# A change to a kernel

A Trainium2 kernel in raw Bass. Each change is traced through the code before it is run; then its result is given, and at the end why.

## The inputs

From the reference program:

~~~python
kernel_name = 'mk_vit_tower_postln_d1_tok_img256_r4_55465c'
~~~

The reference program's inputs, by name, type and shape:

~~~text
x: float32 [4, 1, 1024, 64]
L0_tok_d_gamma_batched: float32 [1024, 1024]
L0_tok_Wq: float32 [64, 64]
L0_tok_bq: float32 [64]
L0_tok_Wk: float32 [64, 64]
L0_tok_bk: float32 [64]
L0_tok_Wv: float32 [64, 64]
L0_tok_bv: float32 [64]
L0_tok_Wo: float32 [64, 64]
L0_tok_bo: float32 [64]
L0_tok_prelu_a: float32 []
L0_attn_W_in: float32 [64, 256]
L0_attn_b_in: float32 [256]
L0_attn_W_conv: float32 [128, 128]
L0_attn_b_conv: float32 [128]
L0_attn_A_log: float32 [128, 16]
L0_attn_W_bc: float32 [128, 32]
L0_attn_b_bc: float32 [32]
L0_attn_W_dt: float32 [128, 128]
L0_attn_b_dt: float32 [128]
L0_attn_W_out: float32 [128, 64]
L0_attn_b_out: float32 [64]
L0_ffn_route_id: int32 [64]
L0_ffn_Wi: float32 [128, 64]
L0_ffn_bi: float32 [128]
L0_ffn_Wr: float32 [2, 16, 128, 128]
L0_ffn_br: float32 [2, 16, 128]
L0_ffn_Ws: float32 [2, 1, 128, 128]
L0_ffn_bs: float32 [2, 1, 128]
L0_ffn_Wo: float32 [64, 128]
L0_ffn_bo: float32 [64]
~~~

## The kernel

This version passes the check below. Parts that the changes do not touch are left out, as marked.

~~~python
from contextlib import ExitStack
import concourse.bass as bass
from concourse import mybir
F32 = mybir.dt.float32
BF16 = mybir.dt.bfloat16
I32 = mybir.dt.int32
ALU = mybir.AluOpType
ACT = mybir.ActivationFunctionType
AX = mybir.AxisListType
P = 128
IMAGES = 4
T = 1024
D = 64
INNER = 128
STATES = 16
HID = 128
EXPERTS = 16
LAYERS = 2
HALF = T // 2
TILES = T // P
GROUPS = 64
GROUPS_IMG = GROUPS // IMAGES
# ... lines 23 to 38 stand in the diff
PACK_COLS = 0
# ... lines 40 to 45 stand in the diff
            return ctx.enter_context(nc.sbuf_tensor(name, shape, dt))
        def ps(name, shape):
            return ctx.enter_context(nc.psum_tensor(name, shape, F32))
        def sem(name):
            return ctx.enter_context(nc.semaphore(name))
        pack = sb("pack", [P, PACK_COLS])
        gam = sb("gam", [P, TILES, T])
        expert_w = sb("expert_w", [P, LAYERS, EXPERTS + 1, HID])
# ... lines 54 to 59 stand in the diff
        onehot = sb("onehot", [EXPERTS, GROUPS])
        route_ok = sb("route_ok", [1, 2, GROUPS])
# ... lines 62 to 72 stand in the diff
        hT = sb("hT", [P, 2, HALF])
        bc = mixed[:, 0, :]
        xc = mixed[:, 1, :]
        gate = sb("gate", [P, 2, T])
        bc3 = sb("bc3", [P, 2, T], BF16)
        delta = sb("delta", [P, 2, T])
        u = sb("u", [P, 2, T])
        decay = sb("decay", [P, 2, T])
        ub = sb("ub", [P, 2, T])
        h = sb("h", [P, 3, T])
        c_row = sb("c_row", [P, 4, T])
        hc = sb("hc", [P, 2, T])
        y_t = sb("y_t", [P, T])
        h1T = y_t[0:D, :]
        ln_x = sb("ln_x", [P, HALF])
        ln_q = sb("ln_q", [P, HALF])
        h1 = sb("h1", [P, HALF])
        h1b = sb("h1b", [P, HALF])
        f = sb("f", [P, T])
        yg = f
        res = ln_q
        acc_y = ps("acc_y", [P, T])
        b_row = ps("b_row", [P, T])
        work = ps("work", [P, T])
        acc_r = ps("acc_r", [P, HALF])
        tail = ps("tail", [P, HALF])
        c_dram = nc.dram_tensor("c_dram", (IMAGES, STATES, T), F32, kind="Internal").ap()
        def const(name, rows=P, row0=0):
            at, cols = PACK_AT[name]
# ... lines 102 to 108 stand in the diff
        s_rw = sem("expert_weights_loaded")
# ... lines 110 to 116 stand in the diff
        s_gb = sem("group_bias_ready")
        s_ws = sem("shared_weights_ready")
        s_cw = sem("combined_weights_ready")
        s_gw = [sem(f"group_weights_loaded_{g}") for g in range(2)]
        work_full = sem("work_full")
        work_read = sem("work_read")
        tail_full = sem("tail_full")
        tail_read = sem("tail_read")
        v_full = sem("v_full")
        v_ready = sem("v_ready")
        gv_done = sem("mixed_used")
        prelu_part = sem("prelu_parts")
        h_ready = sem("h_ready")
        conv_ready = sem("conv_ready")
        gate_ready = sem("gate_ready")
        bc_hi = sem("bc_high_ready")
        bc_rest = sem("bc_rest_ready")
        bc_mid = sem("bc_middle_ready")
        bc_rest2 = sem("bc_rest2_ready")
        bc_split = sem("bc_split_ready")
        c_stored = sem("c_stored")
        sp_step = sem("softplus_steps")
        delta_ready = sem("delta_ready")
        u_ready = sem("u_ready")
        b_ready = sem("b_row_ready")
        decay_ready = sem("decay_ready")
# ... lines 143 to 151 left out
        ln_var = sem("ln_variance")
        ln_std = sem("ln_variance_eps")
        ln_log = sem("ln_log_steps")
# ... lines 155 to 161 stand in the diff
            head = p + 1 if p + 1 < IMAGES else None
            scan = p if 0 <= p < IMAGES else None
            last = p - 1 if p >= 1 else None
            return head, scan, last, STEPS * p + n
        def work_use(image, use):
            return WORK_USES * image + use
        def tail_use(image, use):
            return TAIL_SETUP + TAIL_USES * image + use
        def bcast(ap, shape):
            return ap.unsqueeze(2).broadcast_to(shape)
        block = ctx.enter_context(nc.Block())
        @block.sync
        def _(sp):
            sp.dma_start(x_in[0:D, :], xT[0]).then_inc(s_x, 16)
            sp.dma_start(gam[:, 0, :], gammaT[0:P, :]).then_inc(s_gam[0], 16)
            for j in range(1, TILES):
                sp.dma_start(gam[:, j, :], gammaT[j * P:(j + 1) * P, :]).then_inc(s_gam[j], 16)
            sp.dma_start(expert_w[:, :, 0:EXPERTS, :], routed_w).then_inc(s_rw, 16)
            def load_c(k):
                b, n = k // STEPS, k % STEPS
                if n == 0:
                    sp.wait_ge(c_stored, 16 * (b + 1))
                if k >= 4:
                    sp.wait_ge(hc_ready, k - 3)
                sp.dma_start(c_row[:, k % 4, :], c_dram[b, n, :].partition_broadcast(P)).then_inc(c_loaded[k % 4], 16)
            def load_group(b, g):
                if b >= 1:
                    sp.wait_ge(tail_full, tail_use(b - 1, USE_L2 + g // 8) + 1)
                e = sp.value_load(route_x[0:1, GROUPS_IMG * b + g:GROUPS_IMG * b + g + 1],
                                  min_val=0, max_val=EXPERTS)
                sp.dma_start(group_w[:, g, :, :].unsqueeze(2), expert_w[:, :, bass.ds(e, 1), :])\
                    .then_inc(s_gw[g // 8], 16)
# ... lines 194 to 205 stand in the diff
                            load_c(ahead)
                    if last is not None and n < 8:
                        if last == 0 and n == 0:
                            sp.wait_ge(s_rt, 5)
                            sp.wait_ge(s_cw, 3)
                        load_group(last, 2 * n)
                        load_group(last, 2 * n + 1)
                    if last is not None and n == 15:
                        sp.wait_ge(ln_out, 2 * last + 2)
                        sp.dma_start(out[last].rearrange("(c t) d -> t c d", t=P),
                                     res[:, :].rearrange("p (c d) -> p c d", d=D)).then_inc(stored, 16)
            sp.wait_ge(stored, 16 * IMAGES)
# ... lines 218 to 234 stand in the diff
                    pe.wait_ge(bc_split, b + 1)
                    if b == 0:
                        pe.wait_ge(s_sel, 1)
                if k:
                    pe.wait_ge(ub_ready, k)
                for i in range(2):
                    mm = nc.tensor.matmul(b_row[:, i * HALF:(i + 1) * HALF], sel[:, n, :],
                                          bc3[:, b % 2, i * HALF:(i + 1) * HALF], start=True, stop=True)
                mm.then_inc(b_ready, 1)
            def states_out(k):
                b, n = k // STEPS, k % STEPS
# ... lines 246 to 248 left out
                for c in range(TILES):
                    mm = nc.tensor.matmul(acc_y[:, c * P:(c + 1) * P], hc[:, k % 2, c * P:(c + 1) * P], ident,
                                          start=(n == 0 and c % 4 == 0), stop=(n == STATES - 1), is_transpose=True,
                                          skip_group_check=True)
                mm.then_inc(hc_used, 1)
            def head_part(b, n):
# ... lines 255 to 285 stand in the diff
                        mm = nc.tensor.matmul(acc_r[D * i:D * i + D, :], v_sb[:, j, :],
# ... lines 287 to 311 stand in the diff
                        begin_tail(b, USE_YT + i)
                        if i == 0:
                            pe.wait_ge(y_read, b + 1)
                        for c in range(4 * i, 4 * i + 4):
                            mm = nc.tensor.transpose(tail[:, (c % 4) * P:(c % 4 + 1) * P], y_t[:, c * P:(c + 1) * P], ident)
                        mm.then_inc(tail_full, 1)
                if n == 3:
                    begin_tail(b, USE_OUT1)
                    for c in range(TILES):
                        lo, at = D * (c // 4), (c % 4) * P
                        nc.tensor.matmul(tail[:, c * D:(c + 1) * D], yg[:, c * P:(c + 1) * P], const("w_out"),
                                         start=True, stop=False)
                        mm = nc.tensor.matmul(tail[:, c * D:(c + 1) * D], hT[:, b % 2, at:at + P],
                                              ident[:, lo:lo + D], start=False, stop=True)
                    mm.then_inc(tail_full, 1)
                if n == 8:
                    for i in range(2):
                        begin_tail(b, USE_H1 + i)
                        pe.wait_ge(ln_out, 2 * b + 1)
                        for c in range(4 * i, 4 * i + 4):
                            mm = nc.tensor.transpose(tail[0:D, (c % 4) * P:(c % 4 + 1) * P], h1[:, c * D:(c + 1) * D], ident)
                        mm.then_inc(tail_full, 1)
                if n == 9:
                    for i in range(2):
                        begin_tail(b, USE_F0 + i)
                        nc.tensor.matmul(tail[:, :], const("w_i", D), h1T[:, i * HALF:(i + 1) * HALF],
                                         start=True, stop=True).then_inc(tail_full, 1)
                if n in (10, 11):
                    layer = n - 10
                    for i in range(2):
# ... lines 342 to 356 stand in the diff
                    mm.then_inc(tail_full, 1)
# ... lines 358 to 365 stand in the diff
                        head_part(head, n)
                    if last is not None:
                        last_part(last, n)
                    if p == -1 and n == 13:
                        pe.wait_ge(s_rt, 2)
                        pe.wait_ge(tail_read, 1)
                        for layer in range(LAYERS):
                            mm = nc.tensor.matmul(tail[:, layer * GROUPS:(layer + 1) * GROUPS],
                                                  const("b_r", EXPERTS)[:, layer * HID:(layer + 1) * HID],
                                                  onehot[:, :], start=True, stop=True)
# ... lines 376 to 382 stand in the diff
            def decay_of(k):
                b, n = k // STEPS, k % STEPS
                if n == 0:
                    act.wait_ge(delta_ready, b + 1)
                    if b == 0:
                        act.wait_ge(s_na, 1)
                if k >= 2:
                    act.wait_ge(scan_done, k - 1)
# ... lines 391 to 438 stand in the diff
                    nc.scalar.activation(bc3[D:P, b % 2, :], qT[D:P, :], ACT.Copy).then_inc(bc_mid, 1)
                    act.wait_ge(bc_rest2, b + 1)
                    nc.scalar.activation(bc3[96:P, b % 2, :], qT[96:P, :], ACT.Copy).then_inc(bc_split, 1)
            def last_part(b, n):
                if n == 1:
                    act.wait_ge(hc_used, STEPS * (b + 1))
                    nc.scalar.activation(y_t[:, :], acc_y[:, :], ACT.Copy).then_inc(y_read, 1)
                if n in (6, 14):
# ... lines 447 to 450 left out
                    nc.scalar.activation(ln_s[:, 3, :], ln_s[:, 3, :], ACT.Exp, scale=-0.5).then_inc(ln_log, 1)
                if n == 8:
                    for i in range(2):
                        act.wait_ge(tail_full, tail_use(b, USE_H1 + i) + 1)
                        nc.scalar.activation(h1T[:, i * HALF:(i + 1) * HALF], tail[0:D, :], ACT.Copy)\
                            .then_inc(tail_read, 1)
                if n == 9:
                    for i in range(2):
                        act.wait_ge(tail_full, tail_use(b, USE_F0 + i) + 1)
                        nc.scalar.activation(f[:, i * HALF:(i + 1) * HALF], tail[:, :], ACT.Relu, bias=const("b_i"))\
                            .then_inc(tail_read, 1)
# ... lines 462 to 475 stand in the diff
                        last_part(last, n)
        @block.gpsimd
        def _(pool):
            nc.gpsimd.memset(sel[:, :, :], 0.0).then_inc(s_sel0, 1)
            for i, lo in enumerate((0, 64, 96)):
                pool.wait_ge(s_sel0, i + 1)
                nc.gpsimd.affine_select(out=sel[:, :, :], in_=sel[:, :, :], compare_op=ALU.not_equal, fill=1.0,
# ... lines 483 to 489 stand in the diff
                        .then_inc(s_ws, 1)
                pool.wait_ge(s_ws, 2)
                pool.wait_ge(s_rw, 16)
                for layer in range(LAYERS):
                    w = expert_w[:, layer, 0:EXPERTS, :]
                    nc.gpsimd.tensor_tensor(w, w, expert_w[:, layer, EXPERTS, :].unsqueeze(1)
                                            .broadcast_to([P, EXPERTS, HID]), ALU.add).then_inc(s_cw, 1)
                pool.wait_ge(s_cw, 2)
                pool.sem_inc(s_cw, 1)
            def weigh(k):
                pool.wait_ge(scan_done, k + 1)
                pool.wait_ge(c_loaded[k % 4], 16 * (k // 4 + 1))
                if k >= 2:
                    pool.wait_ge(hc_used, k - 1)
# ... lines 504 to 514 stand in the diff
                    nc.gpsimd.tensor_tensor(qT[:, :], qT[:, :], bc3[:, b % 2, :], ALU.subtract)\
                        .then_inc(bc_rest2, 1)
                    pool.wait_ge(delta_ready, b + 1)
                    if b >= 2:
                        pool.wait_ge(ub_ready, STEPS * (b - 1))
                    nc.gpsimd.tensor_tensor(u[:, b % 2, :], delta[:, b % 2, :], xc, ALU.mult).then_inc(u_ready, 1)
            def last_part(b, n):
                if n == 4:
# ... lines 523 to 525 left out
                    nc.gpsimd.tensor_tensor(ln_q[:, :], ln_x[:, :], ln_x[:, :], ALU.mult).then_inc(ln_sq, 1)
                if n == 8:
                    pool.wait_ge(ln_out, 2 * b + 1)
                    if b:
                        pool.wait_ge(tail_read, tail_use(b - 1, USE_OUT2) + 1)
                    nc.gpsimd.tensor_tensor(h1b[:, :].rearrange("p (c d) -> p c d", d=D),
                                            h1[:, :].rearrange("p (c d) -> p c d", d=D),
                                            const("b_o").unsqueeze(1).broadcast_to([P, TILES, D]), ALU.add)\
                        .then_inc(h1b_ready, 1)
                if n == 13:
# ... lines 536 to 538 left out
                    nc.gpsimd.tensor_tensor(ln_q[:, :], ln_x[:, :], ln_x[:, :], ALU.mult).then_inc(ln_sq, 1)
                if n in (6, 14):
# ... lines 541 to 543 left out
                    nc.gpsimd.tensor_tensor(t, r, r, ALU.mult).then_inc(ln_pow, 1)
                    pool.wait_ge(ln_pow, 4 * count + 1)
                    nc.gpsimd.tensor_tensor(t, t, v, ALU.mult).then_inc(ln_pow, 1)
                    pool.wait_ge(ln_pow, 4 * count + 2)
                    nc.gpsimd.tensor_scalar(t, t, -0.5, 1.5, ALU.mult, ALU.add).then_inc(ln_pow, 1)
                    pool.wait_ge(ln_pow, 4 * count + 3)
                    nc.gpsimd.tensor_tensor(r, r, t, ALU.mult).then_inc(ln_pow, 1)
            for p in PHASES:
                for n in range(STEPS):
                    head, scan, last, k = step_of(p, n)
                    if 0 <= k - 1 < STEPS * IMAGES:
                        weigh(k - 1)
                    if head is not None:
                        head_part(head, n)
                    if last is not None:
                        last_part(last, n)
                    if p == -1 and n == 10:
# ... lines 561 to 576 stand in the diff
                    .then_inc(s_rt, 1)
                nc.vector.tensor_scalar(route_ok[:, 0, :], route_f[0:1, :], 0.0, None, ALU.is_ge).then_inc(s_rt, 1)
                dve.wait_ge(s_rt, 3)
                nc.vector.scalar_tensor_tensor(out=route_ok[:, 1, :], in0=route_f[0:1, :], scalar=float(EXPERTS - 1),
                                               in1=route_ok[:, 0, :], op0=ALU.is_le, op1=ALU.mult).then_inc(s_rt, 1)
                dve.wait_ge(s_rt, 4)
                nc.vector.scalar_tensor_tensor(out=route_ok[:, 0, :], in0=route_f[0:1, :], scalar=float(EXPERTS),
                                               in1=route_ok[:, 1, :], op0=ALU.subtract, op1=ALU.mult)\
                    .then_inc(s_gb, 1)
                dve.wait_ge(s_gb, 1)
                nc.vector.tensor_scalar(route_x[:, :], route_ok[:, 0, :], float(EXPERTS), None, ALU.add)\
                    .then_inc(s_rt, 1)
            def group_bias():
                dve.wait_ge(tail_full, 2)
                for layer in range(LAYERS):
                    at = PACK_AT["b_s"][0] + layer
                    op = nc.vector.tensor_scalar(group_b[:, layer, :], tail[:, layer * GROUPS:(layer + 1) * GROUPS],
                                                 pack[:, at:at + 1], None, ALU.add)
                op.then_inc(tail_read, 1)
            def drive(k):
                b, n = k // STEPS, k % STEPS
                if n == 0:
                    dve.wait_ge(u_ready, b + 1)
# ... lines 600 to 602 left out
                nc.vector.tensor_tensor(ub[:, k % 2, :], u[:, b % 2, :], b_row[:, :], ALU.mult).then_inc(ub_ready, 1)
            def scan_step(k):
                dve.wait_ge(ub_ready, k + 1)
                dve.wait_ge(decay_ready, k + 1)
                if k >= 3:
                    dve.wait_ge(hc_ready, k - 2)
# ... lines 609 to 627 stand in the diff
                            .then_inc(prelu_part, 1)
                    dve.wait_ge(prelu_part, 2 * b + 2)
                    if b >= 2:
                        dve.wait_ge(tail_full, tail_use(b - 2, USE_OUT1) + 1)
                    nc.vector.scalar_tensor_tensor(out=hT[:, b % 2, :], in0=pre[:, 0, :], scalar=const("prelu_a"),
                                                   in1=pre[:, 1, :], op0=ALU.mult, op1=ALU.add).then_inc(h_ready, 1)
            def rows(ap):
                return ap.rearrange("p (c d) -> p c d", d=D)
            def norm(count, part, dst):
                x3 = rows(ln_x[:, :])
                if part == 0:
                    nc.vector.tensor_reduce(ln_s[:, 0, :], x3, AX.X, ALU.add).then_inc(ln_sum, 1)
                    dve.wait_ge(ln_sum, count + 1)
                    nc.vector.scalar_tensor_tensor(out=x3, in0=bcast(ln_s[:, 0, :], [P, TILES, D]), scalar=-1.0 / D,
                                                   in1=x3, op0=ALU.mult, op1=ALU.add).then_inc(ln_cent, 1)
                if part == 1:
                    dve.wait_ge(ln_sq, count + 1)
                    nc.vector.tensor_reduce(ln_s[:, 1, :], rows(ln_q[:, :]), AX.X, ALU.add).then_inc(ln_var, 1)
                    dve.wait_ge(ln_var, count + 1)
                    nc.vector.tensor_scalar(ln_s[:, 2, :], ln_s[:, 1, :], 1.0 / D, EPS, ALU.mult, ALU.add)\
                        .then_inc(ln_std, 1)
                if part == 2:
                    dve.wait_ge(ln_pow, 4 * (count + 1))
                    nc.vector.tensor_tensor(dst, x3, bcast(ln_s[:, 3, :], [P, TILES, D]), ALU.mult).then_inc(ln_out, 1)
            def last_part(b, n):
                if n == 2:
# ... lines 654 to 660 stand in the diff
                    dve.wait_ge(tail_full, tail_use(b, USE_OUT1) + 1)
                    nc.vector.tensor_tensor(rows(ln_x[:, :]), rows(tail[:, :]),
                                            const("b_out").unsqueeze(1).broadcast_to([P, TILES, D]), ALU.add)\
                        .then_inc(tail_read, 1)
                    dve.wait_ge(tail_read, tail_use(b, USE_OUT1) + 1)
                    norm(2 * b, 0, None)
                if n == 6:
                    norm(2 * b, 1, None)
                if n == 7:
# ... lines 670 to 684 stand in the diff
                    nc.vector.tensor_tensor(ln_x[:, :], tail[:, :], h1b[:, :], ALU.add).then_inc(tail_read, 1)
                    dve.wait_ge(tail_read, tail_use(b, USE_OUT2) + 1)
# ... lines 687 to 691 left out
            for p in PHASES:
                for n in range(STEPS):
# ... lines 694 to 703 stand in the diff
                        routes()
                    if p == -1 and n == 13:
                        group_bias()
def kernel(**inputs):
# ... lines 708 to 711 left out
    tok = {n[len("L0_tok_"):]: v for n, v in a.items() if n.startswith("L0_tok_")}
    att = {n[len("L0_attn_"):]: v for n, v in a.items() if n.startswith("L0_attn_")}
    ffn = {n[len("L0_ffn_"):]: v for n, v in a.items() if n.startswith("L0_ffn_")}
    packed = np.zeros((P, PACK_COLS), np.float32)
# ... lines 716 to 730 stand in the diff
    place("w_conv", att["W_conv"])
    place("b_conv", att["b_conv"][:, None])
    for i in range(4):
        place("w_bc", att["W_bc"], 0, 2 * STATES * i)
        place("b_bc", att["b_bc"][:, None], 2 * STATES * i)
    place("w_dt", att["W_dt"])
    place("b_dt", att["b_dt"][:, None])
    place("a_log", att["A_log"])
    place("w_out", att["W_out"])
    place("b_out", np.broadcast_to(att["b_out"], (P, D)))
    place("w_i", ffn["Wi"].T)
    place("b_i", ffn["bi"][:, None])
    place("w_o", ffn["Wo"].T)
    place("b_o", np.broadcast_to(ffn["bo"], (P, D)))
    for layer in range(LAYERS):
        place("b_r", ffn["br"][layer], 0, HID * layer)
        place("b_s", ffn["bs"][layer, 0][:, None], 0, layer)
        place("w_s", ffn["Ws"][layer, 0].T, 0, HID * layer)
# ... lines 749 to 763 left out
~~~

## The check

Each version is built for the chip and then run in the instruction-level simulator with its race detector on. The run must end, and the outputs must be finite and agree with the reference within bounds. A version can fail by a data race, a semaphore race, a deadlock, NaN or inf, wrong values, a read of memory that it has not written, or a refusal by the build. The simulator fills memory that was never written with NaN and refuses most reads of bytes that still belong to an earlier tile.

## Change 1, to the kernel above

~~~diff
--- before.py
+++ after.py
@@ -23,16 +23,21 @@
 GROUP = T // GROUPS_IMG
 STEPS = STATES
 EPS = 1e-5
-USE_Q, USE_K, USE_S = 0, 1, 2
-USE_XM, USE_GATE, USE_CONV, USE_BC, USE_DT = 10, 11, 12, 13, 14
-WORK_USES = 15
+USE_Q, USE_S, USE_CONV, USE_GATE, USE_BC, USE_DT = 0, 2, 18, 20, 22, 24
+WORK_USES = 26
+SCORES = []
+for _count in (0, 2, 2, 1, 2, 1, 2, 1, 2, 1, 2, 0, 0, 0, 0, 0):
+    _first = sum(len(x) for x in SCORES)
+    SCORES.append(range(_first, _first + _count))
 USE_YT, USE_OUT1, USE_H1, USE_F0, USE_L1, USE_L2, USE_OUT2 = 0, 2, 3, 5, 7, 9, 11
 TAIL_USES = 12
 TAIL_SETUP = 2
+AT_SCALE1, AT_SCALE2 = 6, 14
 PACK = [
-    ("wq", 2 * D), ("wk", 2 * D), ("wvb", D + 1), ("wo_tok", D), ("bo_tok", 1), ("prelu_a", 1), ("ident", P),
-    ("w_in", 2 * INNER), ("b_in", 2), ("w_conv", INNER), ("b_conv", 1), ("w_bc", 4 * 2 * STATES), ("b_bc", 1),
-    ("w_dt", INNER), ("b_dt", 1), ("a_log", STATES), ("w_out", D), ("b_out", D), ("w_i", HID), ("b_i", 1),
+    ("wqb", P), ("wkb", P), ("wvb", P), ("wo_tok", D), ("w_main_t", 2 * D), ("w_conv", INNER), ("b_main", 1),
+    ("b_conv", 1), ("bo_tok", 1), ("prelu_a", 1), ("a_log", STATES),
+    ("ident", P), ("w_gate", INNER), ("b_gate", 1), ("w_bc", 4 * 2 * STATES), ("b_bc", 1),
+    ("w_dt", INNER), ("b_dt", 1), ("w_out", D), ("b_out", D), ("w_i", HID), ("b_i", 1),
     ("w_o", D), ("b_o", D), ("b_r", LAYERS * HID), ("b_s", LAYERS), ("w_s", LAYERS * HID), ("expert", 1),
 ]
 PACK_AT = {}
@@ -40,6 +45,7 @@
 for _name, _cols in PACK:
     PACK_AT[_name] = (PACK_COLS, _cols)
     PACK_COLS += _cols
+PACK_FIRST = PACK_AT["ident"][0]
 def vit_layer(nc, xT, gammaT, packed, routed_w, route, out):
     with ExitStack() as ctx:
         def sb(name, shape, dt=F32):
@@ -54,6 +60,9 @@
         group_w = sb("group_w", [P, GROUPS_IMG, LAYERS, HID])
         sel = sb("sel", [P, STATES, P], BF16)
         wvo = sb("wvo", [P, D])
+        wqk = sb("wqk", [P, P])
+        w_mc = sb("w_mc", [P, INNER])
+        b_mc = sb("b_mc", [P, 1])
         neg_a = sb("neg_a", [P, STATES])
         route_i = sb("route_i", [EXPERTS, GROUPS], I32)
         route_f = sb("route_f", [EXPERTS, GROUPS])
@@ -62,11 +71,9 @@
         route_x = sb("route_x", [1, GROUPS], I32)
         group_b = sb("group_b", [P, LAYERS, GROUPS])
         ln_s = sb("ln_s", [P, 5, TILES])
-        x_in = sb("x_in", [D + 1, T])
+        x_in = sb("x_in", [P, T])
         qT = sb("qT", [P, T])
-        kT = sb("kT", [P, T])
-        xm = kT
-        sp_pos = kT
+        sp_pos = sb("sp_pos", [P, T])
         v_sb = sb("v_sb", [P, TILES, D])
         mixed = sb("mixed", [P, 2, T])
         pre = sb("pre", [P, 2, HALF])
@@ -102,7 +109,8 @@
             return pack[row0:row0 + rows, at:at + cols]
         ident = const("ident")
         w_bc4 = const("w_bc")
-        s_pack = sem("pack_loaded")
+        s_pack = sem("first_constants_loaded")
+        s_pack2 = sem("constants_loaded")
         s_gam = [sem(f"gamma_loaded_{j}") for j in range(TILES)]
         s_x = sem("x_loaded")
         s_route = sem("route_loaded")
@@ -110,7 +118,7 @@
         s_ones = sem("ones_row_set")
         s_sel0 = sem("selector_zeroed")
         s_sel = sem("selector_ready")
-        s_wvo = sem("wvo_ready")
+        s_wvo = sem("folded_weights_ready")
         s_ea = sem("exp_a_ready")
         s_na = sem("neg_a_ready")
         s_rt = sem("route_steps")
@@ -155,7 +163,6 @@
         ln_pow = sem("ln_scale_ready")
         ln_out = sem("ln_out")
         h1b_ready = sem("h1_with_bias")
-        relu_done = sem("relu_done")
         stored = sem("out_stored")
         PHASES = range(-1, IMAGES + 1)
         def step_of(p, n):
@@ -194,12 +201,11 @@
             for p in PHASES:
                 for n in range(STEPS):
                     head, scan, last, k = step_of(p, n)
-                    if head is not None and n == 3 and head + 1 < IMAGES:
-                        sp.wait_ge(work_full, work_use(head, USE_K) + 1)
-                        sp.wait_ge(v_full, head + 1)
+                    if head is not None and n == 11 and head + 1 < IMAGES:
+                        sp.wait_ge(work_full, work_use(head, USE_CONV))
                         sp.dma_start(x_in[0:D, :], xT[head + 1]).then_inc(s_x, 16)
                     if head is not None and n == 14:
-                        sp.wait_ge(work_read, work_use(head, USE_BC) + 1)
+                        sp.wait_ge(work_read, work_use(head, USE_BC) + 2)
                         sp.dma_start(c_dram[head], mixed[STATES:2 * STATES, 0, :]).then_inc(c_stored, 16)
                     for ahead in {13: (), 14: (k + 2, k + 3)}.get(n, (k + 3,)):
                         if 0 <= ahead < STEPS * IMAGES:
@@ -218,17 +224,21 @@
         @block.tensor
         def _(pe):
             pe.wait_ge(s_pack, 16)
-            nc.tensor.matmul(tail[0:D + 1, 0:D], const("wvb", D), const("wo_tok", D), start=True, stop=True)\
+            nc.tensor.matmul(tail[:, 0:D], const("wvb", D), const("wo_tok", D), start=True, stop=True)
+            nc.tensor.matmul(tail[:, D:D + P], const("wqb", D), const("wkb", D), start=True, stop=True)
+            nc.tensor.matmul(tail[:, 192:192 + INNER], const("w_main_t"), const("w_conv"), start=True, stop=True)
+            nc.tensor.matmul(tail[:, 320:321], const("w_conv"), const("b_main"), start=True, stop=True)\
                 .then_inc(tail_full, 1)
             def begin_work(image, use):
-                if work_use(image, use):
-                    pe.wait_ge(work_read, work_use(image, use))
+                if work_use(image, use) >= 2:
+                    pe.wait_ge(work_read, work_use(image, use) - 1)
             def begin_tail(image, use):
                 pe.wait_ge(tail_read, tail_use(image, use))
-            def project(weights, moving, lo):
+            def project(image, use, weights, moving):
                 for i in range(2):
-                    mm = nc.tensor.matmul(work[:, i * HALF:(i + 1) * HALF], weights(i), moving(i), start=True, stop=True)
-                return mm
+                    begin_work(image, use + i)
+                    nc.tensor.matmul(work[:, i * HALF:(i + 1) * HALF], weights, moving[:, i * HALF:(i + 1) * HALF],
+                                     start=True, stop=True).then_inc(work_full, 1)
             def states_in(k):
                 b, n = k // STEPS, k % STEPS
                 if n == 0:
@@ -255,31 +265,20 @@
                 if n == 0:
                     pe.wait_ge(s_x, 16 * (b + 1))
                     if b == 0:
-                        pe.wait_ge(s_ones, 1)
-                        pe.wait_ge(s_wvo, 1)
-                    begin_work(b, USE_Q)
-                    project(lambda i: const("wq", D + 1), lambda i: x_in[:, i * HALF:(i + 1) * HALF], 0)\
-                        .then_inc(work_full, 1)
+                        pe.wait_ge(s_ones, 2)
+                        pe.wait_ge(s_wvo, 4)
+                    project(b, USE_Q, wqk[:, :], x_in)
                     if b:
                         pe.wait_ge(prelu_part, 2 * b)
                     for c in range(TILES):
                         mm = nc.tensor.matmul(acc_r[:, c * D:(c + 1) * D], x_in[:, c * P:(c + 1) * P],
-                                              wvo[0:D + 1, :], start=True, stop=True)
+                                              wvo[:, :], start=True, stop=True)
                     mm.then_inc(v_full, 1)
-                    begin_work(b, USE_K)
-                    project(lambda i: const("wk", D + 1), lambda i: x_in[:, i * HALF:(i + 1) * HALF], 0)\
-                        .then_inc(work_full, 1)
-                if 2 <= n < 2 + TILES:
-                    j = n - 2
-                    lo = D * (j % 2)
-                    begin_work(b, USE_S + j)
-                    for i in range(2):
-                        mm = nc.tensor.matmul(work[:, i * HALF:(i + 1) * HALF], kT[lo:lo + D, j * P:(j + 1) * P],
-                                              qT[lo:lo + D, i * HALF:(i + 1) * HALF], start=True, stop=True)
-                    mm.then_inc(work_full, 1)
-                if 3 <= n < 3 + TILES:
-                    j = n - 3
-                    pe.wait_ge(work_read, work_use(b, USE_S + j) + 1)
+                for unit in SCORES[n - 1] if n else ():
+                    j = unit // 2
+                    if unit % 2 == 0:
+                        continue
+                    pe.wait_ge(work_read, work_use(b, USE_S + unit) + 1)
                     if j == 0:
                         pe.wait_ge(v_ready, b + 1)
                     for i in range(2):
@@ -287,25 +286,27 @@
                                               mixed[:, j % 2, i * HALF:(i + 1) * HALF],
                                               start=(j == 0), stop=(j == TILES - 1), skip_group_check=True)
                     mm.then_inc(gv_done, 1)
+                for unit in SCORES[n + 1] if n + 1 < STEPS else ():
+                    j, i = unit // 2, unit % 2
+                    begin_work(b, USE_S + unit)
+                    if unit == 0:
+                        pe.wait_ge(work_read, work_use(b, USE_S))
+                    nc.tensor.matmul(work[:, i * HALF:(i + 1) * HALF], x_in[:, j * P:(j + 1) * P],
+                                     qT[:, i * HALF:(i + 1) * HALF], start=True, stop=True).then_inc(work_full, 1)
                 if n == 11:
                     pe.wait_ge(h_ready, b + 1)
-                    for use, at in ((USE_XM, 0), (USE_GATE, INNER)):
-                        begin_work(b, use)
+                    for use, weights in ((USE_CONV, w_mc), (USE_GATE, const("w_gate"))):
+                        if b == 0:
+                            pe.wait_ge(s_pack2, 16)
                         for i in range(2):
-                            mm = nc.tensor.matmul(work[:, i * HALF:(i + 1) * HALF],
-                                                  const("w_in", D, D * i)[:, at:at + INNER],
-                                                  hT[D * i:D * i + D, b % 2, :], start=True, stop=True)
-                        mm.then_inc(work_full, 1)
+                            begin_work(b, use + i)
+                            nc.tensor.matmul(work[:, i * HALF:(i + 1) * HALF], weights[D * i:D * i + D, :],
+                                             hT[D * i:D * i + D, b % 2, :], start=True, stop=True)\
+                                .then_inc(work_full, 1)
                 if n == 12:
-                    begin_work(b, USE_CONV)
-                    project(lambda i: const("w_conv"), lambda i: xm[:, i * HALF:(i + 1) * HALF], 0)\
-                        .then_inc(work_full, 1)
-                if n == 13:
-                    for use, name in ((USE_BC, "w_bc"), (USE_DT, "w_dt")):
-                        begin_work(b, use)
-                        pe.wait_ge(conv_ready, b + 1)
-                        project(lambda i: const(name), lambda i: xc[:, i * HALF:(i + 1) * HALF], 0)\
-                            .then_inc(work_full, 1)
+                    pe.wait_ge(conv_ready, 2 * b + 2)
+                    project(b, USE_BC, const("w_bc"), xc)
+                    project(b, USE_DT, const("w_dt"), xc)
             def last_part(b, n):
                 if n == 2:
                     for i in range(2):
@@ -342,15 +343,12 @@
                         begin_tail(b, (USE_L1, USE_L2)[layer] + i)
                         if layer == 0:
                             pe.wait_ge(s_gw[i], 16 * 8 * (b + 1))
-                        else:
-                            pe.wait_ge(relu_done, 4 * b + i + 1)
                         for g in range(8 * i, 8 * i + 8):
                             mm = nc.tensor.matmul(tail[:, (g % 8) * GROUP:(g % 8 + 1) * GROUP], group_w[:, g, layer, :],
                                                   f[:, g * GROUP:(g + 1) * GROUP], start=True, stop=True)
                         mm.then_inc(tail_full, 1)
                 if n == 12:
                     begin_tail(b, USE_OUT2)
-                    pe.wait_ge(relu_done, 4 * b + 4)
                     for c in range(TILES):
                         mm = nc.tensor.matmul(tail[:, c * D:(c + 1) * D], f[:, c * P:(c + 1) * P], const("w_o"),
                                               start=True, stop=True)
@@ -358,8 +356,8 @@
             for p in PHASES:
                 for n in range(STEPS):
                     head, scan, last, k = step_of(p, n)
-                    if scan is not None:
-                        states_in(k)
+                    if 0 <= k + 1 < STEPS * IMAGES:
+                        states_in(k + 1)
                     if 0 <= k - 2 < STEPS * IMAGES:
                         states_out(k - 2)
                     if head is not None:
@@ -376,7 +374,9 @@
                         mm.then_inc(tail_full, 1)
         @block.scalar
         def _(act):
-            act.dma_start(pack[:, :], packed).then_inc(s_pack, 16)
+            act.dma_start(pack[:, 0:PACK_FIRST], packed[:, 0:PACK_FIRST]).then_inc(s_pack, 16)
+            act.dma_start(pack[:, PACK_FIRST:], packed[:, PACK_FIRST:]).then_inc(s_pack2, 16)
+            act.preload_act_table_set("natural_log_exp_and_others")
             act.dma_start(route_i[:, :], route.partition_broadcast(EXPERTS)).then_inc(s_route, 16)
             act.wait_ge(s_pack, 16)
             nc.scalar.activation(neg_a[:, :], const("a_log"), ACT.Exp).then_inc(s_ea, 1)
@@ -391,48 +391,50 @@
                 nc.scalar.activation(decay[:, k % 2, :], delta[:, b % 2, :], ACT.Exp, scale=neg_a[:, n:n + 1])\
                     .then_inc(decay_ready, 1)
             def head_part(b, n):
+                def halves(use, dst, func, done, **kw):
+                    for i in range(2):
+                        act.wait_ge(work_full, work_use(b, use + i) + 1)
+                        op = nc.scalar.activation(dst[:, i * HALF:(i + 1) * HALF],
+                                                  work[:, i * HALF:(i + 1) * HALF], func, **kw)
+                        op.then_inc(done, 1)
+                        if done is not work_read:
+                            act.wait_ge(done, 2 * b + i + 1)
+                            act.sem_inc(work_read, 1)
                 if n == 0:
-                    act.wait_ge(work_full, work_use(b, USE_Q) + 1)
-                    nc.scalar.activation(qT[:, :], work[:, :], ACT.Copy).then_inc(work_read, 1)
+                    if b:
+                        act.wait_ge(bc_split, b)
+                    halves(USE_Q, qT, ACT.Copy, work_read)
                     act.wait_ge(v_full, b + 1)
                     nc.scalar.activation(v_sb[:, :, :], acc_r[:, :].rearrange("p (c d) -> p c d", d=D), ACT.Copy)\
                         .then_inc(v_ready, 1)
-                    act.wait_ge(work_full, work_use(b, USE_K) + 1)
-                    nc.scalar.activation(kT[:, :], work[:, :], ACT.Copy).then_inc(work_read, 1)
                 if n == 11:
-                    act.wait_ge(work_full, work_use(b, USE_XM) + 1)
-                    nc.scalar.activation(xm[:, :], work[:, :], ACT.Identity, bias=const("b_in")[:, 0:1])\
-                        .then_inc(work_read, 1)
-                    act.wait_ge(work_full, work_use(b, USE_GATE) + 1)
+                    if b == 0:
+                        act.wait_ge(s_wvo, 4)
+                        act.wait_ge(s_pack2, 16)
+                    halves(USE_CONV, xc, ACT.Silu, conv_ready, bias=b_mc[:, :])
                     if b >= 2:
                         act.wait_ge(tail_read, tail_use(b - 2, USE_YT + 1) + 1)
-                    nc.scalar.activation(gate[:, b % 2, :], work[:, :], ACT.Identity, bias=const("b_in")[:, 1:2])\
-                        .then_inc(work_read, 1)
+                    halves(USE_GATE, gate[:, b % 2, :], ACT.Silu, gate_ready, bias=const("b_gate"))
                 if n == 12:
-                    act.wait_ge(work_full, work_use(b, USE_CONV) + 1)
-                    if b:
-                        act.wait_ge(u_ready, b)
-                    nc.scalar.activation(xc, work[:, :], ACT.Silu, bias=const("b_conv")).then_inc(conv_ready, 1)
-                    act.wait_ge(conv_ready, b + 1)
-                    act.sem_inc(work_read, 1)
-                    nc.scalar.activation(gate[:, b % 2, :], gate[:, b % 2, :], ACT.Silu).then_inc(gate_ready, 1)
-                if n == 13:
-                    act.wait_ge(work_full, work_use(b, USE_BC) + 1)
-                    if b:
-                        act.wait_ge(c_stored, 16 * b)
-                    nc.scalar.activation(bc, work[:, :], ACT.Identity, bias=const("b_bc")).then_inc(work_read, 1)
-                    act.wait_ge(work_full, work_use(b, USE_DT) + 1)
-                    if b >= 2:
-                        act.wait_ge(decay_ready, STEPS * (b - 1))
-                    nc.scalar.activation(delta[:, b % 2, :], work[:, :], ACT.Abs, bias=const("b_dt")).then_inc(sp_step, 1)
-                    nc.scalar.activation(sp_pos[:, :], work[:, :], ACT.Relu, bias=const("b_dt")).then_inc(work_read, 1)
-                    act.wait_ge(sp_step, 3 * b + 1)
-                    nc.scalar.activation(delta[:, b % 2, :], delta[:, b % 2, :], ACT.Exp, scale=-1.0).then_inc(sp_step, 1)
-                    act.wait_ge(work_read, work_use(b, USE_DT) + 1)
+                    halves(USE_BC, bc, ACT.Identity, work_read, bias=const("b_bc"))
+                    act.wait_ge(work_read, work_use(b, USE_BC) + 2)
                     if b >= 2:
                         act.wait_ge(b_ready, STEPS * (b - 1))
                     nc.scalar.activation(bc3[:, b % 2, :], bc, ACT.Copy).then_inc(bc_hi, 1)
-                    act.wait_ge(sp_step, 3 * b + 2)
+                    if b >= 2:
+                        act.wait_ge(decay_ready, STEPS * (b - 1))
+                    if b:
+                        act.wait_ge(delta_ready, b)
+                    for i in range(2):
+                        act.wait_ge(work_full, work_use(b, USE_DT + i) + 1)
+                        at = slice(i * HALF, (i + 1) * HALF)
+                        nc.scalar.activation(delta[:, b % 2, at], work[:, at], ACT.Abs, bias=const("b_dt"))\
+                            .then_inc(sp_step, 1)
+                        nc.scalar.activation(sp_pos[:, at], work[:, at], ACT.Relu, bias=const("b_dt"))\
+                            .then_inc(work_read, 1)
+                    act.wait_ge(sp_step, 4 * b + 2)
+                    nc.scalar.activation(delta[:, b % 2, :], delta[:, b % 2, :], ACT.Exp, scale=-1.0).then_inc(sp_step, 1)
+                    act.wait_ge(sp_step, 4 * b + 3)
                     nc.scalar.activation(delta[:, b % 2, :], delta[:, b % 2, :], ACT.Ln, bias=1.0).then_inc(sp_step, 1)
                 if n == 14:
                     act.wait_ge(bc_rest, b + 1)
@@ -462,14 +464,17 @@
                 if n in (10, 11):
                     layer = n - 10
                     for i in range(2):
-                        act.wait_ge(tail_read, tail_use(b, (USE_L1, USE_L2)[layer] + i) + 1)
-                        nc.scalar.activation(f[:, i * HALF:(i + 1) * HALF], f[:, i * HALF:(i + 1) * HALF], ACT.Relu)\
-                            .then_inc(relu_done, 1)
+                        act.wait_ge(tail_full, tail_use(b, (USE_L1, USE_L2)[layer] + i) + 1)
+                        for g in range(8 * i, 8 * i + 8):
+                            op = nc.scalar.activation(f[:, g * GROUP:(g + 1) * GROUP],
+                                                      tail[:, (g % 8) * GROUP:(g % 8 + 1) * GROUP], ACT.Relu,
+                                                      bias=group_b[:, layer, GROUPS_IMG * b + g:GROUPS_IMG * b + g + 1])
+                        op.then_inc(tail_read, 1)
             for p in PHASES:
                 for n in range(STEPS):
                     head, scan, last, k = step_of(p, n)
-                    if scan is not None:
-                        decay_of(k)
+                    if 0 <= k + 1 < STEPS * IMAGES:
+                        decay_of(k + 1)
                     if head is not None:
                         head_part(head, n)
                     if last is not None:
@@ -483,7 +488,7 @@
                                         base=-lo, pattern=[[-1, STATES], [0, P]], channel_multiplier=1)\
                     .then_inc(s_sel if lo == 96 else s_sel0, 1)
             def combine_weights():
-                pool.wait_ge(s_pack, 16)
+                pool.wait_ge(s_pack2, 16)
                 for layer in range(LAYERS):
                     at = PACK_AT["w_s"][0] + layer * HID
                     nc.gpsimd.tensor_tensor(expert_w[:, layer, EXPERTS, :], pack[:, at:at + HID], ident, ALU.add)\
@@ -504,11 +509,12 @@
                 nc.gpsimd.tensor_tensor(hc[:, k % 2, :], h[:, k % 3, :], c_row[:, k % 4, :], ALU.mult)\
                     .then_inc(hc_ready, 1)
             def head_part(b, n):
-                if n == 13:
+                if n == 12:
                     pool.wait_ge(bc_hi, b + 1)
                     nc.gpsimd.tensor_tensor(qT[:, :], bc, bc3[:, b % 2, :], ALU.subtract).then_inc(bc_rest, 1)
                 if n == 14:
-                    pool.wait_ge(sp_step, 3 * b + 3)
+                    pool.wait_ge(sp_step, 4 * b + 4)
+                    pool.wait_ge(work_read, work_use(b, USE_DT) + 2)
                     nc.gpsimd.tensor_tensor(delta[:, b % 2, :], delta[:, b % 2, :], sp_pos[:, :], ALU.add)\
                         .then_inc(delta_ready, 1)
                     pool.wait_ge(bc_mid, b + 1)
@@ -561,16 +567,22 @@
                         combine_weights()
         @block.vector
         def _(dve):
+            nc.vector.memset(x_in[D:P, :], 0.0).then_inc(s_ones, 1)
+            dve.wait_ge(s_ones, 1)
             nc.vector.memset(x_in[D:D + 1, :], 1.0).then_inc(s_ones, 1)
             dve.wait_ge(tail_full, 1)
-            nc.vector.tensor_copy(wvo[0:D + 1, :], tail[0:D + 1, 0:D]).then_inc(s_wvo, 1)
-            dve.wait_ge(s_wvo, 1)
+            dve.wait_ge(s_pack, 16)
+            nc.vector.tensor_copy(wqk[:, :], tail[:, D:D + P]).then_inc(s_wvo, 1)
+            nc.vector.tensor_copy(wvo[:, :], tail[:, 0:D]).then_inc(s_wvo, 1)
+            nc.vector.tensor_copy(w_mc[:, :], tail[:, 192:192 + INNER]).then_inc(s_wvo, 1)
+            nc.vector.tensor_tensor(b_mc[:, :], tail[:, 320:321], const("b_conv"), ALU.add).then_inc(s_wvo, 1)
+            dve.wait_ge(s_wvo, 4)
             dve.sem_inc(tail_read, 1)
             dve.wait_ge(s_ea, 1)
             nc.vector.tensor_scalar(neg_a[:, :], neg_a[:, :], -1.0, None, ALU.mult).then_inc(s_na, 1)
             def routes():
                 dve.wait_ge(s_route, 16)
-                dve.wait_ge(s_pack, 16)
+                dve.wait_ge(s_pack2, 16)
                 nc.vector.tensor_copy(route_f[:, :], route_i[:, :]).then_inc(s_rt, 1)
                 dve.wait_ge(s_rt, 1)
                 nc.vector.tensor_scalar(onehot[:, :], route_f[:, :], const("expert", EXPERTS), None, ALU.is_equal)\
@@ -609,19 +621,22 @@
                 nc.vector.tensor_tensor_scan(h[:, k % 3, :], decay[:, k % 2, :], ub[:, k % 2, :], 0.0,
                                              ALU.mult, ALU.add).then_inc(scan_done, 1)
             def head_part(b, n):
-                if 2 <= n < 2 + TILES:
-                    j = n - 2
+                for unit in SCORES[n]:
+                    j, i = unit // 2, unit % 2
+                    at = slice(i * HALF, (i + 1) * HALF)
                     if b == 0:
                         dve.wait_ge(s_gam[j], 16)
-                    dve.wait_ge(work_full, work_use(b, USE_S + j) + 1)
-                    if b and j < 2:
-                        dve.wait_ge(*((bc_rest, b), (u_ready, b))[j])
+                    dve.wait_ge(work_full, work_use(b, USE_S + unit) + 1)
+                    if b and unit == 0:
+                        dve.wait_ge(bc_rest, b)
                         dve.wait_ge(c_stored, 16 * b)
-                    if TILES * b + j >= 2:
+                    if b and unit == 2:
+                        dve.wait_ge(u_ready, b)
+                    if TILES * b + j >= 2 and i == 0:
                         dve.wait_ge(gv_done, TILES * b + j - 1)
-                    nc.vector.tensor_tensor(mixed[:, j % 2, :], gam[:, j, :], work[:, :], ALU.mult)\
+                    nc.vector.tensor_tensor(mixed[:, j % 2, at], gam[:, j, at], work[:, at], ALU.mult)\
                         .then_inc(work_read, 1)
-                if n == 10:
+                if n == 11:
                     dve.wait_ge(gv_done, TILES * (b + 1))
                     for i, op in enumerate((ALU.min, ALU.max)):
                         nc.vector.tensor_scalar(pre[:, i, :], acc_r[:, :], const("bo_tok"), 0.0, ALU.add, op)\
@@ -654,7 +669,7 @@
                     for i in range(2):
                         dve.wait_ge(tail_full, tail_use(b, USE_YT + i) + 1)
                         if i == 0:
-                            dve.wait_ge(gate_ready, b + 1)
+                            dve.wait_ge(gate_ready, 2 * b + 2)
                         nc.vector.tensor_tensor(yg[:, i * HALF:(i + 1) * HALF], gate[:, b % 2, i * HALF:(i + 1) * HALF],
                                                 tail[:, :], ALU.mult).then_inc(tail_read, 1)
                 if n == 3:
@@ -670,15 +685,6 @@
                     if b:
                         dve.wait_ge(h1b_ready, b)
                     norm(2 * b, 2, rows(h1[:, :]))
-                if n in (10, 11):
-                    layer = n - 10
-                    for i in range(2):
-                        dve.wait_ge(tail_full, tail_use(b, (USE_L1, USE_L2)[layer] + i) + 1)
-                        g0 = GROUPS_IMG * b + 8 * i
-                        nc.vector.tensor_tensor(
-                            f[:, i * HALF:(i + 1) * HALF].rearrange("p (g t) -> p g t", t=GROUP),
-                            tail[:, :].rearrange("p (g t) -> p g t", t=GROUP),
-                            bcast(group_b[:, layer, g0:g0 + 8], [P, 8, GROUP]), ALU.add).then_inc(tail_read, 1)
                 if n == 12:
                     dve.wait_ge(tail_full, tail_use(b, USE_OUT2) + 1)
                     dve.wait_ge(h1b_ready, b + 1)
@@ -694,10 +700,10 @@
                     head, scan, last, k = step_of(p, n)
                     if scan is not None:
                         drive(k)
-                    if 0 <= k - 1 < STEPS * IMAGES:
-                        scan_step(k - 1)
                     if head is not None:
                         head_part(head, n)
+                    if scan is not None:
+                        scan_step(k)
                     if last is not None:
                         last_part(last, n)
                     if p == -1 and n == 1:
@@ -716,15 +722,15 @@
     def place(name, value, row0=0, col0=0):
         at = PACK_AT[name][0] + col0
         packed[row0:row0 + value.shape[0], at:at + value.shape[1]] = value
+    for name, w, b in (("wqb", tok["Wq"], tok["bq"]), ("wkb", tok["Wk"], tok["bk"]), ("wvb", tok["Wv"], tok["bv"])):
+        place(name, w.T)
+        place(name, b[:, None], 0, D)
     for i in range(2):
-        for name, w, b in (("wq", tok["Wq"], tok["bq"]), ("wk", tok["Wk"], tok["bk"])):
-            place(name, w, 0, D * i)
-            place(name, b[None, :], D, D * i)
+        place("w_main_t", att["W_in"][:, 0:INNER].T, 0, D * i)
+        place("w_gate", att["W_in"][:, INNER:], D * i)
         place("bo_tok", tok["bo"][:, None], D * i)
-        place("w_in", att["W_in"], D * i)
-        place("b_in", att["b_in"][INNER * i:INNER * (i + 1), None], 0, i)
-    place("wvb", tok["Wv"].T)
-    place("wvb", tok["bv"][:, None], 0, D)
+    place("b_main", att["b_in"][0:INNER, None])
+    place("b_gate", att["b_in"][INNER:, None])
     place("wo_tok", tok["Wo"])
     place("prelu_a", np.broadcast_to(tok["prelu_a"].reshape(1, 1), (P, 1)))
     place("ident", np.eye(P, dtype=np.float32))
~~~

### Trace

1. Diff in order.
 - Constants: `WORK_USES = 26`, `SCORES`, new pack order, `PACK_FIRST`.
 - Buffers: adds `wqk`, `w_mc`, `b_mc`, a separate `sp_pos`, and `x_in` of 128 rows; drops `kT`/`xm`.
 - Semaphores: adds `s_pack2`, drops `relu_done`.
 - SP: later `x_in` reload; c store waits `USE_BC` + 2.
 - PE: four setup matmuls into `tail`; half-wise `work`; scores from `x_in`; fused conv; `states_in(k + 1)`.
 - ACT: split pack load, table preload, `halves`, softplus at n=12, layer bias+Relu, `decay_of(k + 1)`.
 - Pool: bc rest at n=12, new `sp_step` counts.
 - DVE: memsets, three weight copies and the `b_mc` add, half scores, prelu at n=11, `scan_step(k)` after the head.
 - Host: packing.

2. Space. Pack was 2076 columns; `wvb` grows by 63, while `w_in` and `b_in` only split, so 2139 × 4 = 8556 B.
 - gam 32768, expert_w 17408, group_w 16384, sel 4096: running 79212.
 - wvo 256, wqk 512, w_mc 512, b_mc 4, neg_a 64: 80560. Route tensors, group_b and ln_s 2208: 82768.
 - x_in, qT, sp_pos 12288; v_sb 2048; mixed 8192; pre 4096; hT 4096: 113488.
 - gate 8192, bc3 4096, delta/u/decay/ub 32768: 158544.
 - h 12288, c_row 16384, hc 8192, y_t 4096, four LN/h1 buffers 8192, f 4096: 211792.
 Padding pack and b_mc to 32 B gives 211840. The Trainium skill's SBUF page gives about 208 KiB usable, 212992 B. It fits with about 1 KiB spare, which is thin. PSUM stays 2+2+2+1+1 = 8 banks.

3. Setup matmuls. Outputs are columns 0:64, 64:192, 192:320 and 320:321, all in the one 512-column bank. Each is a single start matmul, so clearing written bits loses nothing. `wqb`ᵀ·`wkb` gives Wq_aug·Wk_augᵀ, zero beyond index 64. `project(b, USE_Q, wqk, x_in)` gives wqkᵀ·x, and `x_in[:, j*P...]`ᵀ·`qT` gives k_s·q_t, the old orientation. `w_main_t` holds W_inᵀ twice, so `w_mc` rows 0-63 and 64-127 repeat, matching `weights[D * i:D * i + D, :]`. `b_mc` is w_convᵀ·b_main + b_conv. Values agree algebraically.

4. Are rows 65-127 of `x_in` NaN? `memset(x_in[D:P, :], 0.0)` fills them, then the wait on `s_ones` 1 orders the ones row; PE waits `s_ones` 2. The xT load touches only rows 0-63. Clean.

5. Late constants. `ident` onward arrives with `s_pack2`. PE first touches that part at head n=11, after its `s_pack2` wait; `b_r` (n=13) and `ident` (k≥0) come later. ACT waits before `b_gate`. DVE waits in `routes()` at n=1; earlier it uses only `b_conv`, in the first part. Pool waits in `combine_weights`. `prelu_a`, `bo_tok` and `a_log` are in the first part. Each read has its wait.

6. Work counts. Uses per image: Q 0-1, S 2-17, CONV 18-19, GATE 20-21, BC 22-23, DT 24-25. All bases are even, so use u is bank u%2. `begin_work` waits `work_read` ≥ u-1, meaning uses 0..u-2 are read. Use 4 (S2) waits 3: Q0, Q1, S0. Use 18 waits 17. Image 1 use 26 waits 25, covering DT0; use 27 waits 26.
 Can increments from two engines swap? Unit 0 waits `work_use(b, USE_S)`, both Q reads, before DVE may count. CONV follows `h_ready`, which follows all gv and thus S15's read. The order is single at each handover.

7. `SCORES`: n=1 {0,1}, 2 {2,3}, 3 {4}, 4 {5,6}, 5 {7}, 6 {8,9}, 7 {10}, 8 {11,12}, 9 {13}, 10 {14,15}; the sum is 16. PE issues `SCORES[n + 1]` at n, DVE multiplies at n, and PE applies gv at n+1. Unit 4 (j=2) at DVE n=3 needs `gv_done` 8b+1, which PE gives at n=2 from unit 1. Middle: unit 8 (j=4) at n=6 needs gv of j=2, unit 5, issued by PE at n=5. Last: gv j=7 at PE n=11 precedes the `h_ready` wait, and DVE does prelu at n=11. No cycle.

8. Pipeline shift. At step k, DVE `drive(k)` needs b_ready k+1, from PE step k-1. PE `states_in(k+1)` waits ub_ready k+1, which is `drive(k)`. `decay_of(k+1)` waits scan_done k, the scan of k-1, run at DVE step k-1. `scan_step(k)` waits hc_ready k-2, from Pool step k-2. For image 0, k+1=0 falls at p=-1, n=15, after delta_ready and bc_split at n=14. At the end, k+1=63 is issued at k=62 and the guard stops. The drive waits at 600-602 are left out; scan k-2, the old reader of ub[k%2], still precedes `drive(k)` on DVE.

9. Removed waits.
 - ACT no longer waits u_ready before `xc`; DVE waits u_ready b at unit 2, then work_read, PE and h_ready lead to ACT.
 - c_stored before `bc`: DVE waits 16·b at unit 0, the same chain.
 - `qT`: ACT waits bc_split b before Q; Pool's bc rest at n=12 follows `bc_hi`, so every score matmul is complete (the Trainium skill's TensorE page: matmuls complete in program order).
 - `x_in` reload waits work_full 26b+18, all 16 scores, with v before them. The dropped v_full wait is covered.
 - `sp_pos` and delta: wait delta_ready b; for b≥2 decay_ready 16(b-1) too.

10. Softplus counts: two Abs, Exp, Ln = 4 per image. Exp waits 4b+2, Ln 4b+3, Pool 4b+4 plus both Relu reads through `USE_DT` + 2. The Abs read of each work half has no work_read increment, yet the next Relu on ACT carries one; the Trainium skill's PSUM page calls ScalarE's queue strict FIFO. Exp and Ln touch no PSUM.

11. Layers on ACT. `op.then_inc(tail_read, 1)` sits on the last of eight activations in one FIFO. L1 i=1 waits the i=0 read; L2 i=0 waits both L1 reads, so f is rewritten first, making `relu_done` redundant. F1's read covers f before L1. ACT writes f half 0 after tail_full for that half, while PE reads half 1. `group_b` is ordered by tail_read 2, which precedes the first `begin_tail`. DVE's OUT2 count follows ACT's L2.

12. Deadlock at n=11/12: PE GATE0 (use 20) waits 19, ACT's CONV0 at its n=11, which needs ACT past L1 at PE n=10. BC0 waits 21; DT0 waits 23, BC0's read at ACT n=12. Pool n=12 waits bc_hi after `weigh(k - 1)`; PE n=12 needs only weigh(k-2). SP at n=14 needs BC, with C rows up to step 15 already issued. Everything advances.

13. Store of c: work_read 26b+24 means both BC halves are written. `gate_ready` and `conv_ready` use 2b+2 for two halves. Gate's slot waits YT reads of b-2. `preload_act_table_set` is a builder call whose rules are not printed; Silu outside that set only costs loads.

14. Weighing: no race, cycle or wrong value appears. The riskiest new access is the ACT write of `xc` without its u_ready wait, closed by DVE's `dve.wait_ge(u_ready, b)` at unit 2. Residual risk is the thin SBUF margin and the preload call. The forecast is a pass.

Verdict before the run: it passes the check (chance of passing: 84 in 100).

### Result

The version passed the check.

## Why change 1 passed

A near version failed with a data race:

~~~text
PsumBankConflict: PSUM bank conflict (core 0): Activation READ(acc_r) and the earlier DVE READ(acc_r) both use PSUM bank 6, partitions 0-31, and nothing orders them: the earlier instruction is DVE instruction #30 and engine Activation is only synchronized with DVE instructions through #29.
[cut]
~~~

From that version to this one:

~~~diff
--- before.py
+++ after.py
@@ -409,9 +409,4 @@
                         .then_inc(v_ready, 1)
                 if n == 11:
-                    act.wait_ge(gv_done, TILES * (b + 1))
-                    if b:
-                        act.wait_ge(h_ready, b)
-                    nc.scalar.activation(pre[:, 1, :], acc_r[:, :], ACT.Relu, bias=const("bo_tok"))\
-                        .then_inc(prelu_part, 1)
                     if b == 0:
                         act.wait_ge(s_wvo, 4)
@@ -644,6 +639,7 @@
                 if n == 11:
                     dve.wait_ge(gv_done, TILES * (b + 1))
-                    nc.vector.tensor_scalar(pre[:, 0, :], acc_r[:, :], const("bo_tok"), 0.0, ALU.add, ALU.min)\
-                        .then_inc(prelu_part, 1)
+                    for i, op in enumerate((ALU.min, ALU.max)):
+                        nc.vector.tensor_scalar(pre[:, i, :], acc_r[:, :], const("bo_tok"), 0.0, ALU.add, op)\
+                            .then_inc(prelu_part, 1)
                     dve.wait_ge(prelu_part, 2 * b + 2)
                     if b >= 2:
~~~

The easiest place to break is `acc_r`, one PSUM bank that ACT and DVE both read. In this version ACT reads it only for `v_sb`. That read raises `v_ready`; PE waits for it at `j == 0` before the `gv` matmuls, and DVE waits `gv_done` at `TILES * (b + 1)` before the prelu. Both prelu passes then run on DVE in the loop `for i, op in enumerate((ALU.min, ALU.max))`, so no other engine reads the bank beside them. PE writes the next image's `v` product into `acc_r` only after `pe.wait_ge(prelu_part, 2 * b)`.

The near version gave the second pass to ACT as a Relu of `acc_r`. Both engines waited on the same `gv_done` value, and nothing ordered the two reads. The message says Activation is synchronized with DVE only through #29, while the earlier read is #30. Counting DVE's printed instructions from 1 in image 0, 7 at setup, 6 in `routes()` and 16 score multiplies make 29, so #30 is likely the `ALU.min` pass.

The rule is in the message and in the Trainium skill's PSUM page: two engines may not access one bank and quadrant at once, read against read included. That page measured such pairs raising the error on trn2; this kernel was not run on a chip.

The trace in hindsight. The forecast was right. No step traced who reads `acc_r`, the bank of the near version's conflict; step 7 only noted "DVE does prelu at n=11", so that risk went unargued. Steps 6 to 9 carried the rest.

Step 11 is false in "ACT writes f half 0 after tail_full for that half, while PE reads half 1": `begin_tail` for i=1 waits for the half-0 `tail_read`, raised by the last of the eight activations, so PE starts half 1 after that write.

Steps 8 and 12 leaned on left-out waits in `drive` and `states_out`. Step 13 left `preload_act_table_set` open. The pass settles that call for the build, and the SBUF total of step 2 fits.

To carry over. When PSUM evacuation work is moved or split between ScalarE and VectorE, list every reader of each bank and find the wait that orders each cross-engine pair, reads against reads included; a shared wait on the producer does not order two readers.
